# A change to a kernel

A Trainium2 kernel in Tile. Each change is traced through the code before it is run; then its result is given, and at the end why.

## The kernel

This version passes the check below.

~~~python
import math
from contextlib import ExitStack, nullcontext
import concourse.bass as bass
import concourse.tile as tile
from concourse import mybir
from concourse._compat import with_exitstack
F32 = mybir.dt.float32
I32 = mybir.dt.int32
AF = mybir.ActivationFunctionType
ALU = mybir.AluOpType
AX = mybir.AxisListType
PSUM = bass.MemoryType.PSUM
P = 128
EPS = 1e-5
E = 8
G = 2
BK = 256
H0, DK0, DV0 = 4, 32, 64
H1, D1 = 8, 16
_COLS = {}
def _region(B, T):
    return BK + B // G * T
def _blocks(B, T):
    return B // G * T * 2 // BK + E - 1
def _layout(T):
    nc_ = T // P
    at = 0
    for name, n in (
        ("ident", P),
        ("causal", P),
        ("cos", nc_ * 2 * H0 * (DK0 // 2)),
        ("sin", nc_ * 2 * H0 * (DK0 // 2)),
        ("dec1", 2 * H1),
        ("hm0", H0),
        ("hm1", H1),
        ("sm0", H0 * DV0),
        ("sm1", H1 * D1),
        ("gp0", 1),
        ("gp1", 1),
        ("tri", E * E),
        ("ones", P),
        ("reset", E * (nc_ + 1)),
        ("first", E),
        ("e128", E),
        ("blk", 64),
    ):
        _COLS[name] = (at, at + n)
        at += n
    return at
def _constants(B, T):
    import numpy as np
    n = _layout(T)
    c = np.zeros((P, n), np.float64)
    def col(name):
        a, b = _COLS[name]
        return c[:, a:b]
    p = np.arange(P)
    col("ident")[:] = np.eye(P)
    col("causal")[:] = p[:, None] <= p[None, :]
    g0 = 1.0 - np.exp2(-5.0 - np.arange(H0))
    lo, hi = np.log(1.0 / 512.0), np.log(1.0 / 32.0)
    g1 = (1.0 - np.exp(np.linspace(lo, hi, H1))).astype(np.float32).astype(np.float64)
    half = DK0 // 2
    inv = (1.0 / np.float32(10000.0) ** (np.arange(0, DK0, 2, dtype=np.float32) / np.float32(DK0))).astype(np.float32)
    freqs = (np.arange(T, dtype=np.float32)[:, None] * inv[None, :]).astype(np.float64)
    f = freqs.reshape(T // P, P, half).transpose(1, 0, 2)[:, :, None, None, :]
    d = np.stack([g0[None, :] ** (p[:, None] + 1) * DK0**-0.5, g0[None, :] ** -(p[:, None] + 1.0)], 1)
    d = d[:, None, :, :, None]
    col("cos")[:] = (np.cos(f) * d).reshape(P, -1)
    col("sin")[:] = (np.sin(f) * d).reshape(P, -1)
    col("dec1")[:] = np.stack([g1[None, :] ** (p[:, None] + 1), g1[None, :] ** -(p[:, None] + 1.0)], 1).reshape(P, -1)
    h0, h1 = p // DK0, p // D1
    col("hm0")[:] = h0[:, None] == np.arange(H0)[None, :]
    col("hm1")[:] = h1[:, None] == np.arange(H1)[None, :]
    col("gp0")[:] = (g0**P)[h0][:, None]
    col("gp1")[:] = (g1**P)[h1][:, None]
    col("sm0")[:] = (h0[:, None] == np.arange(H0 * DV0)[None, :] // DV0) * col("gp0")
    col("sm1")[:] = (h1[:, None] == np.arange(H1 * D1)[None, :] // D1) * col("gp1")
    e = np.arange(E)
    col("tri")[:] = (e[None, :] < e[:, None]).astype(np.float64).reshape(1, -1)
    col("ones")[:] = 1.0
    r = np.ones((E, T // P + 1))
    r[:, 0] = 0.0
    col("reset")[:] = r.reshape(1, -1)
    col("first")[:] = e * _region(B, T) + BK - 1.0
    col("e128")[:] = e * float(P)
    col("blk")[:] = BK * np.arange(64.0)
    return c.astype(np.float32)
@with_exitstack
def two_layers(
    ctx: ExitStack,
    tc: tile.TileContext,
    x: bass.AP,
    w_in0: bass.AP,
    w_o0: bass.AP,
    gnw0: bass.AP,
    router0: bass.AP,
    ex0: bass.AP,
    w_in1: bass.AP,
    w1: bass.AP,
    w2: bass.AP,
    gnw1: bass.AP,
    gnb1: bass.AP,
    router1: bass.AP,
    ex1: bass.AP,
    consts: bass.AP,
    out: bass.AP,
):
    nc = tc.nc
    B, T, D = x.shape
    C = T // P
    assert D == P and T == 512
    NF0, NF1 = ex0.shape[1] // (3 * P), ex1.shape[1] // (3 * P)
    HV0 = H0 * DV0
    GB = B // G
    RS, NBLK = _region(B, T), _blocks(B, T)
    J = BK // P
    wp = ctx.enter_context(tc.tile_pool(name="wp", bufs=1))
    dp = ctx.enter_context(tc.tile_pool(name="dp", bufs=1, space=bass.MemoryType.DRAM))
    xp = ctx.enter_context(tc.tile_pool(name="xp", bufs=2))
    ap = ctx.enter_context(tc.tile_pool(name="ap", bufs=2))
    sp = ctx.enter_context(tc.tile_pool(name="sp", bufs=2))
    gp = ctx.enter_context(tc.tile_pool(name="gp", bufs=2))
    bp = ctx.enter_context(tc.tile_pool(name="bp", bufs=3))
    fp = ctx.enter_context(tc.tile_pool(name="fp", bufs=3))
    ps_g = ctx.enter_context(tc.tile_pool(name="ps_g", bufs=2, space=PSUM))
    ps_u = ctx.enter_context(tc.tile_pool(name="ps_u", bufs=2, space=PSUM))
    ps_o = ctx.enter_context(tc.tile_pool(name="ps_o", bufs=1, space=PSUM))
    ps_a = ctx.enter_context(tc.tile_pool(name="ps_a", bufs=3, space=PSUM))
    def load_x(b):
        t = xp.tile([P, C, D], F32, tag="x0", name=f"x0_{b}")
        nc.sync.dma_start(out=t, in_=x[b].rearrange("(c p) d -> p c d", p=P))
        return t
    x_next = load_x(0)
    cs = wp.tile([P, consts.shape[1]], F32, name="cs")
    nc.scalar.dma_start(out=cs, in_=consts)
    def const(name):
        a, b = _COLS[name]
        return cs[:, a:b]
    def loaded(name, src, shape):
        t = wp.tile(shape, F32, name=name)
        nc.sync.dma_start(out=t, in_=src)
        return t
    w_in0_sb = loaded("w_in0_sb", w_in0, [P, w_in0.shape[1]])
    w_o0_sb = loaded("w_o0_sb", w_o0.rearrange("(j p) d -> p j d", p=P), [P, HV0 // P, D])
    gnw0_sb = loaded("gnw0_sb", gnw0, [P, 1])
    router0_sb = loaded("router0_sb", router0, [P, E])
    w_in1_sb = loaded("w_in1_sb", w_in1, [P, w_in1.shape[1]])
    w1_sb = loaded("w1_sb", w1, [P, D])
    w2_sb = loaded("w2_sb", w2, [P, D])
    gnw1_sb = loaded("gnw1_sb", gnw1, [P, 1])
    gnb1_sb = loaded("gnb1_sb", gnb1, [P, 1])
    router1_sb = loaded("router1_sb", router1, [P, E])
    nhalf = wp.tile([P, C * H1], F32, name="nhalf")
    nc.gpsimd.memset(nhalf, -0.5)
    ident = const("ident")
    causal = const("causal")
    cos = const("cos").rearrange("p (c g i) -> p c g i", c=C, i=DK0 // 2)
    sin = const("sin").rearrange("p (c g i) -> p c g i", c=C, i=DK0 // 2)
    zeros = wp.tile([P, J, D], F32, name="zeros")
    nc.gpsimd.memset(zeros, 0.0)
    rows_in, rows_out = {}, {}
    for l in range(2):
        for g in range(G):
            t = dp.tile([E * RS, D], F32, name=f"rin_{l}_{g}")
            for e in range(E):
                nc.sync.dma_start(
                    out=t[e * RS : e * RS + BK, :].rearrange("(j p) d -> p j d", p=P), in_=zeros
                )
            rows_in[l, g] = t
            rows_out[l, g] = dp.tile([NBLK * BK, D], F32, name=f"rout_{l}_{g}")
    nc.vector.tensor_scalar(w_o0_sb, w_o0_sb, gnw0_sb, None, ALU.mult)
    def psum_a(name):
        return ps_a.tile([P, 512], F32, tag="psa", name=name)
    def transposed(src, name, tag, bufs=2):
        pt = psum_a(f"pt_{name}")
        for c in range(C):
            nc.tensor.transpose(pt[:, bass.ts(c, P)], src[:, c, :], ident)
        t = xp.tile([P, T], F32, bufs=bufs, tag=tag, name=name)
        nc.scalar.copy(t, pt)
        return t
    def inv_std(var, shape, scale, name):
        n = shape[1]
        for k in shape[2:]:
            n *= k
        ve = sp.tile([P, n], F32, tag=f"ve{n}", name=f"ve_{name}")
        nc.gpsimd.tensor_scalar(ve, var, scale, EPS, ALU.mult, ALU.add)
        rs = sp.tile([P, n], F32, tag=f"rs{n}", name=f"rs_{name}")
        nc.gpsimd.tensor_tensor(rs, ve, nhalf[:, :n], ALU.pow)
        return rs
    def layernorm(r, name, tag, bufs=2):
        stats = sp.tile([P, C, nc.vector.BN_STATS_DIM], F32, tag="stats", name=f"st_{name}")
        mv = sp.tile([P, C, nc.vector.BN_AGGR_DIM], F32, tag="mv", name=f"mv_{name}")
        for c in range(C):
            nc.vector.bn_stats(stats[:, c, :], r[:, c, :])
        for c in range(C):
            nc.vector.bn_aggr(mv[:, c, :], stats[:, c, :])
        rs = inv_std(mv[:, :, 1], [P, C], 1.0, name)
        y = xp.tile([P, C, D], F32, tag=tag, name=name, bufs=bufs)
        for c in range(C):
            nc.vector.tensor_scalar(
                y[:, c, :], r[:, c, :], mv[:, c, 0:1], rs[:, c : c + 1], ALU.subtract, ALU.mult
            )
        return y
    class Group:
        def __init__(self, l, g):
            self.name = f"{l}_{g}"
            self.rows, self.results = rows_in[l, g], rows_out[l, g]
            self.mm = gp.tile([P, GB, 2, C, E], F32, tag="mm", name=f"mm_{self.name}")
            self.slot = gp.tile([P, GB, 2, C], F32, tag="slot", name=f"slot_{self.name}")
            self.w = gp.tile([P, GB, 2, C], F32, tag="gw", name=f"gw_{self.name}")
            self.place = gp.tile([P, GB * 2 * C], I32, tag="place", name=f"place_{self.name}")
            self.blocks = gp.tile([1, 2 * NBLK], I32, tag="blocks", name=f"blocks_{self.name}")
            self.used = const("first")
    def route(b, xt, xT, router, softmax_first, group, name):
        S = [P, C, E]
        k = b % GB
        mm = group.mm[:, k]
        pl = psum_a(f"pl_{name}")
        for c in range(C):
            nc.tensor.matmul(
                pl[:, c * E : (c + 1) * E], xT[:, bass.ts(c, P)], router, start=True, stop=True
            )
        lg = sp.tile(S, F32, tag="lg", name=f"lg_{name}")
        nc.vector.tensor_copy(lg, pl[:, : C * E].rearrange("p (c e) -> p c e", e=E))
        yield
        big = [P, C, E, E]
        lj = lg[:, :, None, :].to_broadcast(big)
        le = lg[:, :, :, None].to_broadcast(big)
        gt = sp.tile(big, F32, tag="gt", name=f"gt_{name}")
        eq = sp.tile(big, F32, tag="eq", name=f"eq_{name}")
        nc.vector.tensor_tensor(gt, lj, le, ALU.is_gt)
        nc.vector.tensor_tensor(eq, lj, le, ALU.is_equal)
        tri = const("tri")[:, None, :].to_broadcast([P, C, E * E])
        flat = eq.rearrange("p c e j -> p c (e j)")
        nc.vector.tensor_tensor(flat, flat, tri, ALU.mult)
        nc.vector.tensor_tensor(gt, gt, eq, ALU.add)
        rank = sp.tile(S, F32, tag="rank", name=f"rank_{name}")
        nc.vector.tensor_reduce(rank, gt, AX.X, ALU.add)
        yield
        ms = sp.tile(S, F32, tag="ms", name=f"ms_{name}")
        nc.vector.tensor_scalar(ms, rank, 2.0, None, ALU.is_lt)
        pc = psum_a(f"pc_{name}")
        nc.tensor.matmul(pc[:, : C * E], causal, ms, start=True, stop=True)
        nc.tensor.matmul(
            pc[:, C * E : 2 * C * E],
            const("ones"),
            ms.rearrange("p c e -> p e c"),
            start=True,
            stop=True,
        )
        nc.vector.tensor_scalar(mm[:, 0], rank, 0.0, None, ALU.is_equal)
        nc.vector.tensor_scalar(mm[:, 1], rank, 1.0, None, ALU.is_equal)
        run = sp.tile([P, E, C + 1], F32, tag="run", name=f"run_{name}")
        nc.vector.tensor_copy(run[:, :, 0], group.used)
        nc.vector.tensor_copy(
            run[:, :, 1:], pc[:, C * E : 2 * C * E].rearrange("p (e c) -> p e c", c=C)
        )
        upto = sp.tile([P, E, C + 1], F32, tag="upto", name=f"upto_{name}")
        nc.vector.tensor_tensor_scan(
            upto.rearrange("p e c -> p (e c)"),
            const("reset"),
            run.rearrange("p e c -> p (e c)"),
            0.0,
            ALU.mult,
            ALU.add,
        )
        group.used = upto[:, :, C]
        row = sp.tile(S, F32, tag="row", name=f"row_{name}")
        nc.vector.tensor_tensor(
            row,
            pc[:, : C * E].rearrange("p (c e) -> p c e", e=E),
            upto[:, :, :C].rearrange("p e c -> p c e"),
            ALU.add,
        )
        pick = sp.tile([P, 2, C, E], F32, tag="pick", name=f"pick_{name}")
        nc.vector.tensor_tensor(
            pick.rearrange("p k c e -> p k (c e)"),
            mm.rearrange("p k c e -> p k (c e)"),
            row.rearrange("p c e -> p (c e)")[:, None, :].to_broadcast([P, 2, C * E]),
            ALU.mult,
        )
        nc.vector.tensor_reduce(group.slot[:, k], pick, AX.X, ALU.add)
        at = sp.tile([P, 2 * C], I32, tag="at", name=f"at_{name}")
        nc.vector.tensor_copy(at, group.slot[:, k].rearrange("p k c -> p (k c)"))
        for i in range(2):
            for c in range(C):
                n = i * C + c
                put = nc.gpsimd.indirect_dma_start(
                    out=group.rows,
                    out_offset=bass.IndirectOffsetOnAxis(ap=at[:, n : n + 1], axis=0),
                    in_=xt[:, c, :],
                    in_offset=None,
                )
                tc.add_to_no_dep_group(f"rows_{group.name}", put.ins)
                tc.declare_no_dep(put.ins, group=f"rows_{group.name}", reason="other rows")
        yield
        v1 = sp.tile([P, C], F32, tag="v1", name=f"v1_{name}")
        nc.vector.tensor_reduce(v1, lg, AX.X, ALU.max)
        z = sp.tile(S, F32, tag="z", name=f"z_{name}")
        nc.vector.tensor_tensor(z, lg, v1[:, :, None].to_broadcast(S), ALU.subtract)
        yield
        sec = sp.tile(S, F32, tag="sec", name=f"sec_{name}")
        if softmax_first:
            th = sp.tile(S, F32, tag="th", name=f"th_{name}")
            nc.scalar.activation(th, z, AF.Tanh, scale=0.5)
            den = sp.tile(S, F32, tag="den", name=f"den_{name}")
            nc.vector.tensor_scalar(den, th, -1.0, 1.0, ALU.mult, ALU.add)
            rec = sp.tile(S, F32, tag="rec", name=f"rec_{name}")
            nc.vector.reciprocal(rec, den)
            ex = sp.tile(S, F32, tag="ex", name=f"ex_{name}")
            nc.vector.scalar_tensor_tensor(ex, th, 1.0, rec, ALU.add, ALU.mult)
            total = sp.tile([P, C], F32, tag="total", name=f"total_{name}")
            nc.vector.tensor_reduce(total, ex, AX.X, ALU.add)
            rtot = sp.tile([P, C], F32, tag="rtot", name=f"rtot_{name}")
            nc.vector.reciprocal(rtot, total)
            yield
            nc.vector.tensor_tensor(sec, ex, mm[:, 1], ALU.mult)
            e2 = sp.tile([P, C], F32, tag="e2", name=f"e2_{name}")
            nc.vector.tensor_reduce(e2, sec, AX.X, ALU.add)
            dif = sp.tile([P, C], F32, tag="dif", name=f"dif_{name}")
            nc.vector.scalar_tensor_tensor(dif, e2, -1.0, rtot, ALU.add, ALU.mult)
        else:
            nc.vector.tensor_tensor(sec, z, mm[:, 1], ALU.mult)
            dif = sp.tile([P, C], F32, tag="dif", name=f"dif_{name}")
            nc.vector.tensor_reduce(dif, sec, AX.X, ALU.add)
        td = sp.tile([P, C], F32, tag="td", name=f"td_{name}")
        nc.scalar.activation(td, dif, AF.Tanh, scale=0.5)
        yield
        nc.vector.tensor_scalar(group.w[:, k, 0], td, -0.5, 0.5, ALU.mult, ALU.add)
        nc.vector.tensor_scalar(group.w[:, k, 1], td, 0.5, 0.5, ALU.mult, ALU.add)
    def sort(group):
        n = group.name
        first, blk = const("first"), const("blk")
        count = sp.tile([P, E], F32, tag="count", name=f"count_{n}")
        nc.vector.tensor_tensor(count, group.used, first, ALU.subtract)
        most = GB * T // BK
        some = [P, E, most]
        gt = sp.tile(some, F32, bufs=1, tag="gtn", name=f"gtn_{n}")
        nc.vector.tensor_tensor(
            gt,
            count[:, :, None].to_broadcast(some),
            blk[:, None, :most].to_broadcast(some),
            ALU.is_gt,
        )
        size = sp.tile([P, E], F32, tag="size", name=f"size_{n}")
        nc.vector.tensor_reduce(size, gt, AX.X, ALU.add)
        nc.vector.tensor_scalar(size, size, float(BK), None, ALU.mult)
        end = sp.tile([P, E], F32, tag="end", name=f"end_{n}")
        nc.vector.tensor_tensor_scan(end, const("ones")[:, :E], size, 0.0, ALU.mult, ALU.add)
        begin = sp.tile([P, E], F32, tag="begin", name=f"begin_{n}")
        nc.vector.tensor_tensor(begin, end, size, ALU.subtract)
        all_ = [1, NBLK, E]
        def over(v):
            return v[:1, None, :].to_broadcast(all_)
        at = blk[:1, :NBLK, None].to_broadcast(all_)
        mine = sp.tile(all_, F32, bufs=1, tag="mine", name=f"mine_{n}")
        nc.vector.tensor_tensor(mine, at, over(begin), ALU.is_ge)
        less = sp.tile(all_, F32, bufs=1, tag="less", name=f"less_{n}")
        nc.vector.tensor_tensor(less, at, over(end), ALU.is_lt)
        nc.vector.tensor_tensor(mine, mine, less, ALU.mult)
        start = sp.tile(all_, F32, bufs=1, tag="start", name=f"start_{n}")
        nc.vector.tensor_tensor(start, at, over(begin), ALU.subtract)
        top = sp.tile([P, E], F32, tag="top", name=f"top_{n}")
        nc.vector.tensor_scalar(top, count, float(-BK), None, ALU.add)
        nc.vector.tensor_tensor(start, start, over(top), ALU.min)
        nc.vector.tensor_tensor(start, start, over(first), ALU.add)
        nc.vector.tensor_scalar(start, start, 1.0, None, ALU.add)
        nc.vector.tensor_tensor(start, start, mine, ALU.mult)
        bt = sp.tile([1, 2, NBLK], F32, bufs=1, tag="bt", name=f"bt_{n}")
        nc.vector.tensor_reduce(bt[:, 0], start, AX.X, ALU.add)
        nc.vector.tensor_tensor(mine, mine, over(const("e128")), ALU.mult)
        nc.vector.tensor_reduce(bt[:, 1], mine, AX.X, ALU.add)
        nc.vector.tensor_copy(group.blocks, bt.rearrange("p k n -> p (k n)"))
        yield
        R = GB * 2 * C
        each = [P, R, E]
        def wide(v):
            return v[:, None, :].to_broadcast(each)
        shift = sp.tile([P, E], F32, tag="shift", name=f"shift_{n}")
        nc.vector.scalar_tensor_tensor(shift, begin, -1.0, first, ALU.add, ALU.subtract)
        from_ = sp.tile([P, E], F32, tag="from", name=f"from_{n}")
        nc.vector.scalar_tensor_tensor(from_, size, float(1 - BK), first, ALU.add, ALU.add)
        late = sp.tile([P, E], F32, tag="late", name=f"late_{n}")
        nc.vector.tensor_tensor(late, size, count, ALU.subtract)
        slot = group.slot.rearrange("p b k c -> p (b k c)")
        mm = group.mm.rearrange("p b k c e -> p (b k c) e")
        pos = sp.tile(each, F32, bufs=1, tag="pos", name=f"pos_{n}")
        nc.vector.tensor_tensor(pos, slot[:, :, None].to_broadcast(each), wide(from_), ALU.is_ge)
        nc.vector.tensor_tensor(pos, pos, wide(late), ALU.mult)
        nc.vector.tensor_tensor(pos, pos, wide(shift), ALU.add)
        nc.vector.tensor_tensor(pos, pos, mm, ALU.mult)
        add = sp.tile([P, R], F32, bufs=1, tag="addp", name=f"addp_{n}")
        nc.vector.tensor_reduce(add, pos, AX.X, ALU.add)
        nc.vector.tensor_tensor(group.place, add, slot, ALU.add)
        yield
    def retention(H, dv, q_k_v, sm, gp, hm, result, name):
        hv = H * dv
        HB = 512 // P
        state = None
        for c in range(C):
            qk, v = q_k_v(c)
            yield
            pq = psum_a(f"pq_{name}_{c}")
            for j in range(2):
                nc.tensor.transpose(pq[:, bass.ts(j, P)], qk[:, bass.ts(j, P)], ident)
            qkT = ap.tile([P, 2, P], F32, tag="qkT", name=f"qkT_{name}_{c}")
            nc.scalar.copy(qkT.rearrange("p a t -> p (a t)"), pq[:, : 2 * P])
            qm = ap.tile([P, H, P], F32, tag="qm", name=f"qm_{name}_{c}")
            shape = [P, H, P]
            nc.vector.tensor_tensor(
                qm,
                qkT[:, 0, None, :].to_broadcast(shape),
                hm[:, :, None].to_broadcast(shape),
                ALU.mult,
            )
            yield
            scT = ap.tile([P, H, P], F32, tag="scT", name=f"scT_{name}_{c}")
            for i in range(H // HB):
                psc = psum_a(f"psc_{name}_{c}_{i}").rearrange("p (h t) -> p h t", t=P)
                nc.tensor.matmul(
                    psc, qkT[:, 1, :], qm[:, i * HB : (i + 1) * HB, :], start=True, stop=True
                )
                nc.vector.tensor_tensor(
                    scT[:, i * HB : (i + 1) * HB, :],
                    psc,
                    causal[:, None, :].to_broadcast([P, HB, P]),
                    ALU.mult,
                )
            yield
            po = psum_a(f"po_{name}_{c}")
            if state is not None:
                nc.tensor.matmul(po[:, :hv], qkT[:, 0, :], state, start=True, stop=False)
            for h in range(H):
                nc.tensor.matmul(
                    po[:, h * dv : (h + 1) * dv],
                    scT[:, h, :],
                    v[:, h * dv : (h + 1) * dv],
                    start=state is None,
                    stop=state is None or h == H - 1,
                )
            result(c, po[:, :hv])
            if c + 1 < C:
                pk = psum_a(f"pk_{name}_{c}")
                nc.tensor.matmul(pk[:, :hv], qk[:, P : 2 * P], v, start=True, stop=True)
                new = ap.tile([P, hv], F32, tag=f"state{H}", name=f"state_{name}_{c}")
                nc.vector.tensor_tensor(new, pk[:, :hv], sm, ALU.mult)
                if state is not None:
                    both = ap.tile([P, hv], F32, tag=f"state{H}b", name=f"stateb_{name}_{c}")
                    nc.vector.scalar_tensor_tensor(both, state, gp, new, ALU.mult, ALU.add)
                    new = both
                state = new
            yield
    def attention0(b, xt, group):
        n = f"a0_{b}"
        xT = transposed(xt, f"xT_{n}", "xT0", 1)
        yield
        og = ap.tile([P, C, HV0], F32, bufs=1, tag="og", name=f"og_{n}")
        ss = sp.tile([P, C, H0], F32, tag="ss", name=f"ss_{n}")
        gates = {}
        def q_k_v(c):
            lhsT = xT[:, bass.ts(c, P)]
            pa = psum_a(f"pa_{n}_{c}")
            nc.tensor.matmul(pa, lhsT, w_in0_sb[:, :512], start=True, stop=True)
            pb = psum_a(f"pb_{n}_{c}")
            nc.tensor.matmul(pb[:, :HV0], lhsT, w_in0_sb[:, 512:], start=True, stop=True)
            half = DK0 // 2
            shape = [P, 2 * H0, 2, half]
            src = pa[:, : 2 * P].rearrange("p (g s i) -> p g s i", s=2, i=half)
            qa = ap.tile(shape, F32, bufs=1, tag="qa", name=f"qa_{n}_{c}")
            qb = ap.tile(shape, F32, bufs=1, tag="qb", name=f"qb_{n}_{c}")
            nc.vector.tensor_tensor(qa, src, cos[:, c, :, None, :].to_broadcast(shape), ALU.mult)
            nc.vector.tensor_tensor(qb, src, sin[:, c, :, None, :].to_broadcast(shape), ALU.mult)
            v = ap.tile([P, HV0], F32, tag="v0", name=f"v_{n}_{c}")
            nc.scalar.copy(v, pa[:, 2 * P :])
            qk = ap.tile([P, 2 * P], F32, tag="qk0", name=f"qk_{n}_{c}")
            dst = qk.rearrange("p (g s i) -> p g s i", s=2, i=half)
            nc.gpsimd.tensor_tensor(dst[:, :, 0, :], qa[:, :, 0, :], qb[:, :, 1, :], ALU.subtract)
            nc.gpsimd.tensor_tensor(dst[:, :, 1, :], qa[:, :, 1, :], qb[:, :, 0, :], ALU.add)
            sg = ap.tile([P, HV0], F32, tag="sg0", name=f"sg_{n}_{c}")
            nc.scalar.activation(sg, pb[:, :HV0], AF.Silu)
            gates[c] = sg
            return qk, v
        def result(c, po):
            sq = ap.tile([P, H0, DV0], F32, bufs=1, tag="sq0", name=f"sq_{n}_{c}")
            nc.scalar.activation(sq.rearrange("p h e -> p (h e)"), po, AF.Square)
            nc.vector.tensor_reduce(ss[:, c, :], sq, AX.X, ALU.add)
            nc.vector.tensor_tensor(og[:, c, :], po, gates.pop(c), ALU.mult)
        yield from retention(H0, DV0, q_k_v, const("sm0"), const("gp0"), const("hm0"), result, n)
        rs = inv_std(ss.rearrange("p c h -> p (c h)"), [P, C * H0], 1.0 / DV0, n)
        heads = og.rearrange("p c (h e) -> p (c h) e", e=DV0)
        nc.vector.tensor_tensor(
            heads, heads, rs[:, :, None].to_broadcast([P, C * H0, DV0]), ALU.mult
        )
        yield
        onT = []
        for j in range(HV0 // P):
            pt = psum_a(f"pon_{n}_{j}")
            for c in range(C):
                nc.tensor.transpose(pt[:, bass.ts(c, P)], og[:, c, bass.ts(j, P)], ident)
            t = ap.tile([P, T], F32, bufs=1, tag=f"onT{j}", name=f"onT_{n}_{j}")
            nc.scalar.copy(t, pt)
            onT.append(t)
            yield
        py = psum_a(f"py_{n}")
        for c in range(C):
            for j, t in enumerate(onT):
                nc.tensor.matmul(
                    py[:, bass.ts(c, P)],
                    t[:, bass.ts(c, P)],
                    w_o0_sb[:, j, :],
                    start=j == 0,
                    stop=j == len(onT) - 1,
                )
        r = ap.tile([P, C, D], F32, bufs=1, tag="r", name=f"r_{n}")
        nc.vector.tensor_tensor(r, py.rearrange("p (c d) -> p c d", d=D), xt, ALU.add)
        yield
        x1 = layernorm(r, f"x1_{b}", "xr", B + 2)
        yield
        x1T = transposed(x1, f"x1T_{b}", "x1T")
        yield
        yield from route(b, x1, x1T, router0_sb, True, group, f"f0_{b}")
        return x1
    def attention1(b, xt, group):
        n = f"a1_{b}"
        xT = transposed(xt, f"xT_{n}", "x2T", 1)
        yield
        pg = psum_a(f"pg_{n}")
        nc.tensor.matmul(pg, w1_sb, xT, start=True, stop=True)
        sg = ap.tile([P, T], F32, bufs=1, tag="sg1", name=f"sg_{n}")
        nc.scalar.activation(sg, pg, AF.Silu)
        yield
        o = ap.tile([P, C * H1, D1], F32, bufs=1, tag="o1", name=f"o_{n}")
        def q_k_v(c):
            pa = psum_a(f"pa_{n}_{c}")
            nc.tensor.matmul(
                pa[:, : 3 * P], xT[:, bass.ts(c, P)], w_in1_sb, start=True, stop=True
            )
            qk = ap.tile([P, 2 * P], F32, tag="qk1", name=f"qk_{n}_{c}")
            shape = [P, 2 * H1, D1]
            nc.vector.tensor_tensor(
                qk.rearrange("p (g i) -> p g i", i=D1),
                pa[:, : 2 * P].rearrange("p (g i) -> p g i", i=D1),
                const("dec1")[:, :, None].to_broadcast(shape),
                ALU.mult,
            )
            v = ap.tile([P, D], F32, tag="v1", name=f"v_{n}_{c}")
            nc.scalar.copy(v, pa[:, 2 * P : 3 * P])
            return qk, v
        def result(c, po):
            nc.scalar.copy(o[:, c * H1 : (c + 1) * H1, :].rearrange("p h e -> p (h e)"), po)
        yield from retention(H1, D1, q_k_v, const("sm1"), const("gp1"), const("hm1"), result, n)
        G = C * H1
        shape = [P, G, D1]
        su = sp.tile([P, G], F32, tag="su", name=f"su_{n}")
        nc.vector.tensor_reduce(su, o, AX.X, ALU.add)
        mu = sp.tile([P, G], F32, tag="mu", name=f"mu_{n}")
        nc.vector.tensor_scalar(mu, su, 1.0 / D1, None, ALU.mult)
        nc.vector.tensor_tensor(o, o, mu[:, :, None].to_broadcast(shape), ALU.subtract)
        sq = ap.tile(shape, F32, bufs=1, tag="sq1", name=f"sq_{n}")
        nc.scalar.activation(sq, o, AF.Square)
        va = sp.tile([P, G], F32, tag="va", name=f"va_{n}")
        nc.vector.tensor_reduce(va, sq, AX.X, ALU.add)
        yield
        rs = inv_std(va, [P, G], 1.0 / D1, n)
        nc.vector.tensor_tensor(o, o, rs[:, :, None].to_broadcast(shape), ALU.mult)
        ret = o.rearrange("p (c h) e -> p c (h e)", c=C)
        yield
        pt = psum_a(f"pret_{n}")
        for c in range(C):
            nc.tensor.transpose(pt[:, bass.ts(c, P)], ret[:, c, :], ident)
        rT = ap.tile([P, T], F32, bufs=1, tag="rT", name=f"rT_{n}")
        nc.vector.tensor_scalar(rT, pt, gnw1_sb, gnb1_sb, ALU.mult, ALU.add)
        nc.gpsimd.tensor_tensor(rT, rT, sg, ALU.add)
        yield
        py = psum_a(f"py_{n}")
        for c in range(C):
            nc.tensor.matmul(
                py[:, bass.ts(c, P)], rT[:, bass.ts(c, P)], w2_sb, start=True, stop=True
            )
        r = ap.tile([P, C, D], F32, bufs=1, tag="r", name=f"r_{n}")
        nc.vector.tensor_tensor(r, py.rearrange("p (c d) -> p c d", d=D), xt, ALU.add)
        yield
        x3 = layernorm(r, f"x3_{b}", "xr", B + 2)
        yield
        x3T = transposed(x3, f"x3T_{b}", "x3T")
        yield
        yield from route(b, x3, x3T, router1_sb, False, group, f"f1_{b}")
        return x3
    def experts(group, ex, nf):
        F = nf * P
        U = 512 // BK
        def down(i, w, h):
            py = ps_o.tile([P, J, D], F32, tag="pso", name=f"py_{group.name}_{i}")
            for j in range(J):
                for f in range(nf):
                    nc.tensor.matmul(
                        py[:, j, :],
                        h[:, f, bass.ts(j, P)],
                        w[:, 2 * F + f * P : 2 * F + (f + 1) * P],
                        start=f == 0,
                        stop=f == nf - 1,
                    )
            yb = bp.tile([P, J, D], F32, tag="yb", name=f"yb_{group.name}_{i}")
            nc.scalar.copy(yb, py)
            nc.sync.dma_start(
                out=group.results[bass.ts(i, BK), :].rearrange("(j p) d -> p j d", p=P), in_=yb
            )
        held = None
        for i in range(NBLK):
            n = f"{group.name}_{i}"
            with tc.issue_after(loads[-2].ins) if len(loads) > 1 else nullcontext():
                row = nc.sync.value_load(
                    group.blocks[:1, i : i + 1], min_val=0, max_val=E * RS - BK
                )
                wrow = nc.sync.value_load(
                    group.blocks[:1, NBLK + i : NBLK + i + 1], min_val=0, max_val=(E - 1) * P
                )
            w = bp.tile([P, 3 * F], F32, tag="w", name=f"w_{n}")
            nc.sync.dma_start(out=w, in_=ex[bass.ds(wrow, P), :])
            xb = bp.tile([P, J, D], F32, tag="xb", name=f"xb_{n}")
            load = nc.sync.dma_start(
                out=xb, in_=group.rows[bass.ds(row, BK), :].rearrange("(j p) d -> p j d", p=P)
            )
            loads.append(load)
            pt = psum_a(f"pt_{n}")
            for j in range(J):
                nc.tensor.transpose(pt[:, bass.ts(j, P)], xb[:, j, :], ident)
            xbT = bp.tile([P, BK], F32, tag="xbT", name=f"xbT_{n}")
            nc.vector.tensor_copy(xbT, pt[:, :BK])
            h = bp.tile([P, nf, BK], F32, tag="h", name=f"h_{n}")
            for u in range(nf // U):
                pg = ps_g.tile([P, U, BK], F32, tag="psg", name=f"pg_{n}_{u}")
                pu = ps_u.tile([P, U, BK], F32, tag="psu", name=f"pu_{n}_{u}")
                for v in range(U):
                    f = u * U + v
                    nc.tensor.matmul(pg[:, v, :], w[:, bass.ts(f, P)], xbT, start=True, stop=True)
                for v in range(U):
                    f = u * U + v
                    nc.tensor.matmul(
                        pu[:, v, :], w[:, F + f * P : F + (f + 1) * P], xbT, start=True, stop=True
                    )
                sg = bp.tile([P, U, BK], F32, tag="sg", name=f"sg_{n}_{u}")
                nc.scalar.activation(sg, pg, AF.Silu)
                nc.vector.tensor_tensor(h[:, u * U : (u + 1) * U, :], sg, pu, ALU.mult)
                yield
            if held is not None:
                down(*held)
            held = (i, w, h)
            yield
        down(*held)
        yield
    def combined(b, xt, group, name, tag):
        k = b % GB
        y = ap.tile([P, 2, C, D], F32, tag="yg", name=f"yg_{name}")
        for i in range(2):
            for c in range(C):
                n = (k * 2 + i) * C + c
                nc.gpsimd.indirect_dma_start(
                    out=y[:, i, c, :],
                    out_offset=None,
                    in_=group.results,
                    in_offset=bass.IndirectOffsetOnAxis(ap=group.place[:, n : n + 1], axis=0),
                )
        yield
        flat = y.rearrange("p k c d -> p (k c) d")
        w = group.w[:, k].rearrange("p k c -> p (k c)")
        nc.vector.tensor_tensor(
            flat, flat, w[:, :, None].to_broadcast([P, 2 * C, D]), ALU.mult
        )
        r = fp.tile([P, C, D], F32, bufs=2, tag="rf", name=f"r_{name}")
        nc.vector.tensor_tensor(r, y[:, 0], xt, ALU.add)
        nc.vector.tensor_tensor(r, r, y[:, 1], ALU.add)
        yield
        return layernorm(r, f"y_{name}", tag)
    def store(b, y):
        nc.sync.dma_start(out=out[b].rearrange("(c p) d -> p c d", p=P), in_=y)
    groups = {}
    loads = []
    x1s, x3s = {}, {}
    def layer0(g):
        nonlocal x_next
        group = groups[0, g] = Group(0, g)
        for b in range(g * GB, (g + 1) * GB):
            xt = x_next
            if b + 1 < B:
                x_next = load_x(b + 1)
            x1s[b] = yield from attention0(b, xt, group)
        yield from sort(group)
    def layer1(g):
        group = groups[1, g] = Group(1, g)
        for b in range(g * GB, (g + 1) * GB):
            x2 = yield from combined(b, x1s.pop(b), groups[0, g], f"c0_{b}", "x2")
            x3s[b] = yield from attention1(b, x2, group)
        yield from sort(group)
    def final(g):
        for b in range(g * GB, (g + 1) * GB):
            y = yield from combined(b, x3s.pop(b), groups[1, g], f"c1_{b}", "x2")
            store(b, y)
            yield
    def streams(r):
        if r < G:
            yield layer0(r)
        if 0 <= r - G < G:
            yield layer1(r - G)
        if 0 <= r - G - 2 < G:
            yield final(r - G - 2)
        if 0 <= r - 1 < G:
            yield experts(groups[0, r - 1], ex0, NF0)
        if 0 <= r - 1 - G < G:
            yield experts(groups[1, r - 1 - G], ex1, NF1)
    for r in range(2 * G + 2):
        live = list(streams(r))
        while live:
            live = [s for s in live if next(s, live) is not live]
_OUT = "out_dram"
def kernel(**inputs):
    import numpy as np
    import concourse.bacc as bacc
    from concourse.bass_utils import run_bass_kernel_spmd
    a = {k: np.asarray(v) for k, v in inputs.items()}
    def c(v):
        return np.ascontiguousarray(v)
    def blocks(w):
        full = np.zeros((H1 * D1, H1 * D1), w.dtype)
        for h in range(H1):
            full[h * D1 : (h + 1) * D1, h * D1 : (h + 1) * D1] = w[h]
        return full
    def experts(gating, up, down):
        n, f, d = down.shape
        down = down.reshape(n, f // P, P, d).transpose(0, 2, 1, 3).reshape(n, P, f // P * d)
        return np.concatenate([gating, up, down], axis=2).reshape(n * P, -1)
    x = a["L0_attn_x"]
    B, T, D = x.shape
    arrays = {
        "x": c(x),
        "w_in0": c(
            np.concatenate(
                [a["L0_attn_Wq"].T, a["L0_attn_Wk"].T, a["L0_attn_Wv"].T, a["L0_attn_Wg"].T], axis=1
            )
        ),
        "w_o0": c(a["L0_attn_Wo"].T),
        "gnw0": c(np.concatenate([a["L0_attn_g_norm_w"]] * (P // DV0))[:, None]),
        "router0": c(a["L0_ffn_router_kernel_DE"]),
        "ex0": c(
            experts(
                a["L0_ffn_kernel_gating_EDF"],
                a["L0_ffn_kernel_up_EDF"],
                a["L0_ffn_kernel_down_EFD"],
            )
        ),
        "w_in1": c(
            np.concatenate(
                [blocks(a["L1_attn_Wq"]), blocks(a["L1_attn_Wk"]), blocks(a["L1_attn_Wv"])], axis=1
            )
        ),
        "w1": c(a["L1_attn_W1"]),
        "w2": c(a["L1_attn_W2"]),
        "gnw1": c(a["L1_attn_gn_w"][:, None]),
        "gnb1": c(a["L1_attn_gn_b"][:, None]),
        "router1": c(a["L1_ffn_Wg"]),
        "ex1": c(experts(a["L1_ffn_W1"], a["L1_ffn_W3"], a["L1_ffn_W2"])),
        "consts": _constants(B, T),
    }
    arrays = {f"in_{k}_dram": v for k, v in arrays.items()}
    nc = bacc.Bacc("TRN2", target_bir_lowering=False, num_devices=1)
    args = [
        nc.dram_tensor(k, v.shape, mybir.dt.from_np(v.dtype), kind="ExternalInput").ap()
        for k, v in arrays.items()
    ]
    args.append(nc.dram_tensor(_OUT, (B, T, D), F32, kind="ExternalOutput").ap())
    with tile.TileContext(nc) as tc:
        two_layers(tc, *args)
    r = run_bass_kernel_spmd(nc, [arrays], core_ids=[0])
    return r.results[0][_OUT]
~~~

## The check

Each version is built for the chip and then run in the instruction-level simulator with its race detector on. The run must end, and the outputs must be finite and agree with the reference within bounds. A version can fail by a data race, a semaphore race, a deadlock, NaN or inf, wrong values, a read of memory that it has not written, or a refusal by the build. The simulator fills memory that was never written with NaN and refuses most reads of bytes that still belong to an earlier tile. Tile gives a tile its slot at its first write; tiles of one tag take their slots in the order in which the code first writes them, while other ready work may be reordered; a deadlock over slots is found when the kernel is built.

## Change 1, to the kernel above

~~~diff
--- before.py
+++ after.py
@@ -131,7 +131,6 @@
         t = xp.tile([P, C, D], F32, tag="x0", name=f"x0_{b}")
         nc.sync.dma_start(out=t, in_=x[b].rearrange("(c p) d -> p c d", p=P))
         return t
-    x_next = load_x(0)
     cs = wp.tile([P, consts.shape[1]], F32, name="cs")
     nc.scalar.dma_start(out=cs, in_=consts)
     def const(name):
@@ -678,20 +677,31 @@
     groups = {}
     loads = []
     x1s, x3s = {}, {}
+    def side_by_side(*streams):
+        live = list(streams)
+        while live:
+            for s in list(live):
+                if next(s, live) is live:
+                    live.remove(s)
+                else:
+                    yield
     def layer0(g):
-        nonlocal x_next
         group = groups[0, g] = Group(0, g)
-        for b in range(g * GB, (g + 1) * GB):
-            xt = x_next
-            if b + 1 < B:
-                x_next = load_x(b + 1)
-            x1s[b] = yield from attention0(b, xt, group)
+        def some(bs):
+            for b in bs:
+                xt = load_x(b)
+                x1s[b] = yield from attention0(b, xt, group)
+        bs = range(g * GB, (g + 1) * GB)
+        yield from side_by_side(some(bs[::2]), some(bs[1::2]))
         yield from sort(group)
     def layer1(g):
         group = groups[1, g] = Group(1, g)
-        for b in range(g * GB, (g + 1) * GB):
-            x2 = yield from combined(b, x1s.pop(b), groups[0, g], f"c0_{b}", "x2")
-            x3s[b] = yield from attention1(b, x2, group)
+        def some(bs):
+            for b in bs:
+                x2 = yield from combined(b, x1s.pop(b), groups[0, g], f"c0_{b}", "x2")
+                x3s[b] = yield from attention1(b, x2, group)
+        bs = range(g * GB, (g + 1) * GB)
+        yield from side_by_side(some(bs[::2]), some(bs[1::2]))
         yield from sort(group)
     def final(g):
         for b in range(g * GB, (g + 1) * GB):
@@ -700,19 +710,24 @@
             yield
     def streams(r):
         if r < G:
-            yield layer0(r)
+            yield layer0(r), GB * S0
         if 0 <= r - G < G:
-            yield layer1(r - G)
+            yield layer1(r - G), GB * S1
         if 0 <= r - G - 2 < G:
-            yield final(r - G - 2)
+            yield final(r - G - 2), GB * 3
         if 0 <= r - 1 < G:
-            yield experts(groups[0, r - 1], ex0, NF0)
+            yield experts(groups[0, r - 1], ex0, NF0), NBLK * 2 + 1
         if 0 <= r - 1 - G < G:
-            yield experts(groups[1, r - 1 - G], ex1, NF1)
+            yield experts(groups[1, r - 1 - G], ex1, NF1), NBLK * 3 + 1
+    S0, S1 = 31, 33
     for r in range(2 * G + 2):
-        live = list(streams(r))
+        live = [[0, n, s] for s, n in streams(r)]
         while live:
-            live = [s for s in live if next(s, live) is not live]
+            s = min(live, key=lambda s: s[0] / s[1])
+            s[0] += 1
+            if next(s[2], live) is live:
+                print("steps", r, s[0], s[1])
+                live.remove(s)
 _OUT = "out_dram"
 def kernel(**inputs):
     import numpy as np
~~~

### Trace

1. The hunks in the diff's order.
- Early `x_next = load_x(0)` is removed. It touches pool `xp`, tag `x0` (bufs=2) and the sync queue.
- `side_by_side` is new. It advances several generators in turn and touches no memory itself.
- `layer0` now loads `xt = load_x(b)` inside each stream and runs even-indexed and odd-indexed sequences as two streams. It touches every tag of `attention0` and `route`, among them `xT0`, `og`, `r`, `qa`, `qb`, `sq0`, `onT0/1`, `psa`, `upto`.
- `layer1` gets the same split over `combined` and `attention1`: `x2T`, `sg1`, `o1`, `rT`, `r`, `psa`.
- `streams` yields pairs (generator, step estimate), and the driver advances the stream with the least progress ratio and prints at its end. No `bufs` value changes anywhere.

2. Driver. Is `S0` defined before use? `S0, S1 = 31, 33` precedes `for r in range(2 * G + 2)`, and `streams` is a closure evaluated by the `list` comprehension after it. `min` compares only `s[0] / s[1]`. `next(s[2], live) is live` detects exhaustion, because the generators yield None. An `attention0` takes 1 + 16 (four per chunk) + 1 + 2 + 1 + 1 + 1 + 6 = 29 yields against the estimate 31. The estimate sets pacing only, so the mismatch harms nothing. Closed.

3. Round order. Are `groups[0, r-1]` and the expert inputs ready? A round ends only when `live` is empty, so `layer0(0)` with its `sort` is traced before `experts(groups[0, 0], ...)` in round 1. In `side_by_side`, `for s in list(live)` iterates a copy, so `live.remove(s)` skips nothing. `sort(group)` comes after both streams end. Closed.

4. The running count. Can two interleaved routes read the same `group.used`? The lines from `nc.vector.tensor_copy(run[:, :, 0], group.used)` to `group.used = upto[:, :, C]` contain no `yield`, so each route takes the previous total and publishes its own in one step. Tag `upto` has two slots: route k reads k-1 while writing k. `mm`, `slot` and `w` are indexed by `k = b % GB`. Row numbers therefore stay distinct. Closed.

5. Input tiles. Stream A holds `x0_0` and stream B holds `x0_1`, which are the two slots of `x0`. A's next load is traced after its own `r` has read `xt`. The removed prefetch had no other reader, since `x_next` is gone from `layer0` too. Closed for this tag.

6. Single-slot tiles. B (the batch) is not printed. The split has a second stream when GB is at least 2; `bs[::2]` and `bs[1::2]` only make sense there. Take stream A with b=0 and stream B with b=1, in round 0.
- A's first step: `xT = transposed(xt, f"xT_{n}", "xT0", 1)`, which makes `pt_A` in `psa`, then `nc.scalar.copy(t, pt)` into the only slot of `xT0`. It then yields.
- B's first step: the same call makes `pt_B` in `psa`, then a copy into tag `xT0`, again with one slot.
- A's second step: `q_k_v(0)` writes `pa_A0` and `pb_A0`, reading `xT_A`.
- B's second step: `q_k_v(0)` writes `pa_B0`, reading `xT_B`.
- A's third to fifth steps hold `pq_A0`, `psc_A0`, `po_A0`, `pk_A0`; `q_k_v(1)` comes at its sixth step, `q_k_v(2)` at its tenth and `q_k_v(3)` at its fourteenth.

7. Question: when can `xT_B` get its slot? Only once `xT_A` is released, after its last accessor, which is the matmul pair of A's `q_k_v(3)`: `nc.tensor.matmul(pb[:, :HV0], lhsT, w_in0_sb[:, 512:], ...)` with `lhsT = xT[:, bass.ts(c, P)]`, c=3. These write `pa_A3` and `pb_A3`, tiles of tag `psa`.

8. Can A run ahead to chunk 3 while B's copy waits? Other ready work may move, but tiles of one tag are first written in code order. In `psa` the order is `pt_A, pt_B, pa_A0, pb_A0, pa_B0, pb_B0, pq_A0, ...`, with `pa_A3` much later. `pa_B0`'s first write is the matmul that reads `xT_B`. So:
- `pa_A3` waits for `pa_B0` to be first written;
- `pa_B0` waits for `xT_B`;
- `xT_B` waits for the release of `xT_A`;
- that release waits for the matmul into `pa_A3`.
This is a closed cycle. `pt_B` also sits in one of the three `psa` slots meanwhile, but three or more slots would not open it, because the order alone closes it. A cannot even place `pq_A0`.

9. Is this a matter of schedule? No edge depends on timing: one slot, a data dependence and the tag's write order. In the earlier sequential code all reads of `xT_A` precede the write of `xT_B` in code order, so the edge ran one way.

10. Other places with the same shape. `og` (bufs=1) is written chunk by chunk: B's `og[:, 0, :]` is traced before A's `og[:, 1, :]`, yet needs A's `og` released after the transposes into `pon_A`, which are later `psa` tiles. In layer 1, `x2T`, `sg1` and `o1` have one slot each and also span several yields. `qa`, `qb` and `sq0` are written and consumed within one step, so they close. The two-slot tags, such as `state4`, would also be shared by two streams, with two live state tiles at once; this comes after the first cycle and is not followed further.

11. Could it appear as a race or wrong values instead? Tile makes a write wait for the slot's release, so no overwrite of live `xT_A` happens. The cycle stops slot allocation while the kernel is built, before any simulated value exists.

12. Weighing: the pacing, the running count and the input loads close. The single-slot `xT0` held across four chunks by one stream, while the other stream's `psa` tiles stand ahead in order, is certain for any GB of at least 2. Only GB = 1 would leave the second stream empty. The forecast is a deadlock over slots found at the build.

Verdict before the run: it deadlocks (chance of passing: 4 in 100).

### Result

The version deadlocked.

~~~text
DeadlockException: Deadlock detected!
Tile x0_2_780 (needed by I-781, InstDMACopy from kernel.py::132) is waiting for a slot of tag 'x0' of pool 'xp' (bufs=2); all of that tag's slots are held by x0_0_162, x0_1_171.
Tile xT_a0_1_178 (needed by I-179, InstTensorCopy from kernel.py::179) is waiting for a slot of tag 'xT0' of pool 'xp' (bufs=1); all of that tag's slots are held by xT_a0_0_169.
If the tiles on a line above must be live at the same time, raise bufs= for their tag or give some of them another tag.
  line 787, in kernel: with tile.TileContext(nc) as tc:
~~~

## Trying a fix

Steps 6 to 8 found it: xT_a0_1_178 waits for the one xT0 slot, held by xT_a0_0_169; x0_2_780, behind x0_0_162 and x0_1_171, follows. Step 10's tags need two slots, as do onT, r and rT; both state tags and gw need three.

~~~diff
--- before.py
+++ after.py
@@ -208,5 +208,5 @@
             self.mm = gp.tile([P, GB, 2, C, E], F32, tag="mm", name=f"mm_{self.name}")
             self.slot = gp.tile([P, GB, 2, C], F32, tag="slot", name=f"slot_{self.name}")
-            self.w = gp.tile([P, GB, 2, C], F32, tag="gw", name=f"gw_{self.name}")
+            self.w = gp.tile([P, GB, 2, C], F32, bufs=3, tag="gw", name=f"gw_{self.name}")
             self.place = gp.tile([P, GB * 2 * C], I32, tag="place", name=f"place_{self.name}")
             self.blocks = gp.tile([1, 2 * NBLK], I32, tag="blocks", name=f"blocks_{self.name}")
@@ -443,8 +443,8 @@
                 pk = psum_a(f"pk_{name}_{c}")
                 nc.tensor.matmul(pk[:, :hv], qk[:, P : 2 * P], v, start=True, stop=True)
-                new = ap.tile([P, hv], F32, tag=f"state{H}", name=f"state_{name}_{c}")
+                new = ap.tile([P, hv], F32, bufs=3, tag="state", name=f"state_{name}_{c}")
                 nc.vector.tensor_tensor(new, pk[:, :hv], sm, ALU.mult)
                 if state is not None:
-                    both = ap.tile([P, hv], F32, tag=f"state{H}b", name=f"stateb_{name}_{c}")
+                    both = ap.tile([P, hv], F32, bufs=3, tag="stateb", name=f"stateb_{name}_{c}")
                     nc.vector.scalar_tensor_tensor(both, state, gp, new, ALU.mult, ALU.add)
                     new = both
@@ -453,7 +453,7 @@
     def attention0(b, xt, group):
         n = f"a0_{b}"
-        xT = transposed(xt, f"xT_{n}", "xT0", 1)
-        yield
-        og = ap.tile([P, C, HV0], F32, bufs=1, tag="og", name=f"og_{n}")
+        xT = transposed(xt, f"xT_{n}", "xT0", 2)
+        yield
+        og = ap.tile([P, C, HV0], F32, bufs=2, tag="og", name=f"og_{n}")
         ss = sp.tile([P, C, H0], F32, tag="ss", name=f"ss_{n}")
         gates = {}
@@ -498,5 +498,5 @@
             for c in range(C):
                 nc.tensor.transpose(pt[:, bass.ts(c, P)], og[:, c, bass.ts(j, P)], ident)
-            t = ap.tile([P, T], F32, bufs=1, tag=f"onT{j}", name=f"onT_{n}_{j}")
+            t = ap.tile([P, T], F32, bufs=2, tag=f"onT{j}", name=f"onT_{n}_{j}")
             nc.scalar.copy(t, pt)
             onT.append(t)
@@ -512,5 +512,5 @@
                     stop=j == len(onT) - 1,
                 )
-        r = ap.tile([P, C, D], F32, bufs=1, tag="r", name=f"r_{n}")
+        r = ap.tile([P, C, D], F32, bufs=2, tag="r", name=f"r_{n}")
         nc.vector.tensor_tensor(r, py.rearrange("p (c d) -> p c d", d=D), xt, ALU.add)
         yield
@@ -523,12 +523,12 @@
     def attention1(b, xt, group):
         n = f"a1_{b}"
-        xT = transposed(xt, f"xT_{n}", "x2T", 1)
+        xT = transposed(xt, f"xT_{n}", "xT0", 2)
         yield
         pg = psum_a(f"pg_{n}")
         nc.tensor.matmul(pg, w1_sb, xT, start=True, stop=True)
-        sg = ap.tile([P, T], F32, bufs=1, tag="sg1", name=f"sg_{n}")
+        sg = ap.tile([P, T], F32, bufs=2, tag="onT0", name=f"sg_{n}")
         nc.scalar.activation(sg, pg, AF.Silu)
         yield
-        o = ap.tile([P, C * H1, D1], F32, bufs=1, tag="o1", name=f"o_{n}")
+        o = ap.tile([P, C * H1, D1], F32, bufs=2, tag="onT1", name=f"o_{n}")
         def q_k_v(c):
             pa = psum_a(f"pa_{n}_{c}")
@@ -569,5 +569,5 @@
         for c in range(C):
             nc.tensor.transpose(pt[:, bass.ts(c, P)], ret[:, c, :], ident)
-        rT = ap.tile([P, T], F32, bufs=1, tag="rT", name=f"rT_{n}")
+        rT = ap.tile([P, T], F32, bufs=2, tag="og", name=f"rT_{n}")
         nc.vector.tensor_scalar(rT, pt, gnw1_sb, gnb1_sb, ALU.mult, ALU.add)
         nc.gpsimd.tensor_tensor(rT, rT, sg, ALU.add)
@@ -578,5 +578,5 @@
                 py[:, bass.ts(c, P)], rT[:, bass.ts(c, P)], w2_sb, start=True, stop=True
             )
-        r = ap.tile([P, C, D], F32, bufs=1, tag="r", name=f"r_{n}")
+        r = ap.tile([P, C, D], F32, bufs=2, tag="r", name=f"r_{n}")
         nc.vector.tensor_tensor(r, py.rearrange("p (c d) -> p c d", d=D), xt, ALU.add)
         yield
~~~

In code order no tag now has more live tiles than slots, so the earliest waiting instruction can always go. psa tiles close within one step. layer0 and layer1 never share a round, so xT0, onT0, onT1, og and the state tags serve both without crossing. That holds the SBUF growth near 4 KiB per partition, for og with rT and for r. The remaining risk is a miscounted live range, or a race that the deadlock hid; both seem small. Chance of passing: 88 in 100.

The patched version was refused by the build.

~~~text
ValueError: Not enough space for pool "fp" with 4 kb per partition, max_allocated=0 in MemoryType.SB. There was 1.5625 kb per partition left
  Pool allocated at kernel.py:125
  line 788, in kernel: two_layers(tc, *args)
~~~

### A second try, on top of the first

The build now stops at allocating pool fp, before it can look for slots, so the run does not test the first cause; the first patch fell short on SBUF. The pool fp wants 4 kb per partition, two rf slots of C * D * 4 bytes, and 1.5625 kb was left, so 2.4375 kb is missing. The patch had added 2 kb for og with rT, 2 kb for the second r slot, and a gw slot; the merged state tags came out even. A repair must free 2.4375 kb without removing a slot that two streams need. Tag qm already has two slots of 4 kb, sized by H1. One stream holds a qm tile only from its masking to its scores, and r only after retention has ended, until layernorm. It never holds both, so r fits in qm and its own 4 kb goes.

~~~diff
--- before.py
+++ after.py
@@ -512,5 +512,5 @@
                     stop=j == len(onT) - 1,
                 )
-        r = ap.tile([P, C, D], F32, bufs=2, tag="r", name=f"r_{n}")
+        r = ap.tile([P, C, D], F32, bufs=2, tag="qm", name=f"r_{n}")
         nc.vector.tensor_tensor(r, py.rearrange("p (c d) -> p c d", d=D), xt, ALU.add)
         yield
@@ -578,5 +578,5 @@
                 py[:, bass.ts(c, P)], rT[:, bass.ts(c, P)], w2_sb, start=True, stop=True
             )
-        r = ap.tile([P, C, D], F32, bufs=2, tag="r", name=f"r_{n}")
+        r = ap.tile([P, C, D], F32, bufs=2, tag="qm", name=f"r_{n}")
         nc.vector.tensor_tensor(r, py.rearrange("p (c d) -> p c d", d=D), xt, ALU.add)
         yield
~~~

Dropping tag r returns 4 kb, so 5.5625 kb stands before fp, which needs 4. Each of the two streams has at most one tile of qm live, so its two slots suffice and code order still admits every first write. The remaining risk is what the space refusal hid: a live range miscounted in another tag, or a race in the interleaved order. The count over the yields found neither. Chance of passing: 88 in 100.

The patched version passed the check.

The slots and pools now fit, and the run shows no race; it was not on a chip. The patch cures the fault; no hunk ran alone.

The first try says tags need slots "as do onT, r and rT" and "gw need three": too strong. With two `gw` slots, the third group's tile waits only for `combined` to read the first group's weights, and those reads wait for nothing behind it; the sequential kernel passed with two. Its "Step 10's tags need two slots" is too strong for `sg1`: with one slot, stream 1's `pg` only keeps one of the three `psa` slots until stream 0's `rT` has read its `sg`. With one `onT0` slot, `py` of stream 0 still finds a third `psa` slot. Given up: separate slots for `r` and `qm`, and for both layers' merged tags.

## Why change 1 failed

The case rests on one rule: tiles of one tag are first written in code order, whatever else is reordered. It comes from the check's statement of Tile. With it, a stream cannot run ahead to the last reader of its single-slot tile when that reader writes a `psa` tile that stands behind a waiting `psa` tile of the other stream.

Sequential batches protected the passing kernel: every read of one batch's `xT0` tile preceded the next batch's write.

The first try showed a second limit, space: a pool takes room for all slots of all its tags, so an added slot is paid for even where its tile is short-lived. The last patch pays by putting `r` under `qm`. A stream is never in retention and at `r` together, so two streams hold at most two tiles of that tag.

On a chip. The build stops while the instructions are being ordered, so no program exists and nothing reaches a chip.

The trace in hindsight. Steps 6 to 8 decided it and hold: one `xT0` slot, last read at chunk 3, and `psa` order. The yield count recounts to 29, and chunks 1 to 3 do start at steps 6, 10 and 14.

The message settles only `xT0` and the wait on `x0`. Step 10's further places were never run alone. Its `og` argument is thin, since that write is no `psa` tile; the stronger one is that stream 1's `po` and `sg0` tiles stay held while `og` waits, and the two `sg0` slots then stop stream 0's chunk 2. Step 10 is wrong to list `sg1` as a place of the same shape: the last reader of `sg` writes `rT`, and no `psa` tile of stream 1 ahead of that reader depends on stream 1's `sg`.

Step 10 left `state4` unfollowed: `state_A0` and `state_B0` fill two slots, while `new` of chunk 1 needs a third before `both` reads `state_A0`. At chunk 2 the tag of `both` meets the same cycle. Neither was run alone; the patched version gives each merged state tag three slots.

To carry over. When sequential generators are interleaved, count for every tag the tiles that both streams hold across a `yield`, add any that a step writes while the held ones are still to be read (as with `state4`), and compare with `bufs`. A count above `bufs` is a place to follow through the order, not yet a deadlock, as `onT0` shows. A single-slot tile whose last reader writes a tag shared with the other stream deadlocks once a tile of the other stream whose first write depends on the next tile for that slot comes earlier in that tag's order. Then add up the bytes of the new slots: where the pools no longer fit, let tiles that one stream never holds together share a tag.
